# A change to a kernel

A Trainium2 kernel in raw Bass. Each change is traced through the code before it is run; then its result is given, and at the end why.

## The inputs

The reference program's inputs, by name, type and shape:

~~~text
x: float32 [3125, 64]
src: int32 [50000]
dst: int32 [50000]
edge_attr_64: float32 [50000, 64]
edge_type_8: int32 [50000]
edge_weight: float32 [50000]
L0_gnn_W1: float32 [128, 192]
L0_gnn_b1: float32 [128]
L0_gnn_W2: float32 [128, 384]
L0_gnn_b2: float32 [128]
L0_gnn_W3: float32 [64, 384]
L0_gnn_b3: float32 [64]
L1_gnn_W1: float32 [8, 64, 64]
L1_gnn_root1: float32 [64, 64]
L1_gnn_b1: float32 [64]
L1_gnn_W2: float32 [8, 64, 64]
L1_gnn_root2: float32 [64, 64]
L1_gnn_b2: float32 [64]
L2_gnn_W1: float32 [64, 64]
L2_gnn_b1: float32 [64]
L2_gnn_W2: float32 [64, 64]
L2_gnn_b2: float32 [64]
L3_gnn_W1_msg: float32 [128, 64]
L3_gnn_b1_msg: float32 [64]
L3_gnn_W1_app: float32 [128, 64]
L3_gnn_b1_app: float32 [64]
L3_gnn_W2_msg: float32 [128, 64]
L3_gnn_b2_msg: float32 [64]
L3_gnn_W2_app: float32 [128, 64]
L3_gnn_b2_app: float32 [64]
~~~

## The kernel

This version passes the check below. Parts that the changes do not touch are left out, as marked.

~~~python
from contextlib import ExitStack
import concourse.bass as bass
from concourse import mybir
FP32 = mybir.dt.float32
BF16 = mybir.dt.bfloat16
I32 = mybir.dt.int32
ALU = mybir.AluOpType
ACT = mybir.ActivationFunctionType
AX = mybir.AxisListType
P = 128
NODES = 3125
EDGES = 50000
F = 64
HID = 128
TYPES = 8
LN_EPS = 1e-5
SLOPE = 0.01
NB = -(-NODES // P)
FULLB = NODES // P
LASTN = NODES - FULLB * P
ROWS = NB * P
COLS = EDGES // P
TAIL = EDGES - COLS * P
EC = COLS + 1
SENT = NB * P
GRP = 8
RING = 4
TILES = -(-((EDGES + NB * (P - 1)) // P + 1) // (GRP * RING)) * GRP * RING
ITERS = TILES // (GRP * RING)
GPP = TILES // GRP
SLOTS = TILES * P
TILES_D = TILES + -(-(SLOTS - EDGES) // P)
META = 4
REC = META + F
SCOL = 15
SSTEPS = COLS // (2 * SCOL)
assert SSTEPS * 2 * SCOL == COLS
DCOL = 16
DSTEPS = TILES // (2 * DCOL)
assert DSTEPS * 2 * DCOL == TILES
MCH = 8
MT = TILES // MCH
PST = 10
PATCHES = -(-(TILES + NB * (NB - 1)) // (2 * PST)) * 2 * PST
PSTEPS = PATCHES // PST
PIN = 2 * PST
POUT = [2 * PST, PST]
PBANKS = 5
CBANKS = 2
CSETS = [GPP, PSTEPS - GPP]
assert CSETS[0] % 2 == CSETS[1] % 2 == 0 and CSETS[1] == GPP - 2
PH = PATCHES // 2
TK = 4
TQ = TILES // TK
BANK = 512
NG = 5
GB = NB // NG
assert NG * GB == NB
PASSES = (
# ... lines 60 to 62 left out
NPASS = len(PASSES)
GATHERS = [n for n, q in enumerate(PASSES) if not q.get("dense")]
DENSE = [n for n, q in enumerate(PASSES) if q.get("dense")]
ND = 6
CHB = 5
NCH = NB // CHB
TB = 5
PROJ = {
# ... lines 71 to 87 left out
def gnn_kernel(nc, a, out):
    ctx = ExitStack()
    with ctx:
        def sb(name, shape, dt=FP32):
            return ctx.enter_context(nc.sbuf_tensor(name, shape, dt))
        def sem(name):
            return ctx.enter_context(nc.semaphore(name))
        def dram(name, shape, dt=FP32):
            return nc.dram_tensor(name, shape, dt, kind="Internal").ap()
# ... lines 97 to 118 left out
        flat_sel = sel_ring[:, :, :, :].rearrange("p s g c -> p (s g c)")
# ... lines 120 to 124 left out
        big = sb("big", [P, NCH * CHB * P])
# ... lines 126 to 151 left out
        AEQ = (NB + 1) * TILES // 2
# ... lines 153 to 164 left out
        p_src, p_loc, p_keep = (area[:, o + n * PATCHES:o + (n + 1) * PATCHES] for n in range(3))
# ... lines 166 to 170 left out
        def nodes(name, d):
            return sb(name, [P, NB, d])
        x = nodes("x", F)
        xf = nodes("xf", HID)
        agg = nodes("agg", HID)
        h1 = area[:, 0:NB * HID].rearrange("p (b d) -> p b d", b=NB)
        hop = area[:, NB * HID:2 * NB * HID].rearrange("p (b d) -> p b d", b=NB)
        part = area[:, 2 * NB * HID:3 * NB * HID].rearrange("p (b d) -> p b d", b=NB)
        t64 = nodes("t64", F)
        r64 = nodes("r64", F)
        h64 = nodes("h64", F)
        def slots_of(t, n):
            return t[:, 0:n * P].rearrange("p (j c) -> p j c", j=n)
        flat_agg = agg[:, :, :].rearrange("p b d -> p (b d)")
        flat_xf = xf[:, :, :].rearrange("p b d -> p (b d)")
        flat_t64 = t64[:, :, :].rearrange("p b d -> p (b d)")
        to_rings = [slots_of(big[:, :], PIN), slots_of(flat_agg, PIN)]
        from_rings = [slots_of(flat_sel, PIN), slots_of(flat_xf, PIN)]
        patch_rings = [slots_of(flat_agg, POUT[0]), slots_of(flat_t64, POUT[1])]
        SUB = [range(0, 3), range(3, CHB)]
        turned_ring = area[:, 0:2 * 3 * P].rearrange("p (u c) -> p u c", u=2)
        xT = sb("xT", [P, 3, GB * P])
        mean = sb("mean", [P, NB])
        var = sb("var", [P, NB])
        std = sb("std", [P, NB])
        rstd = sb("rstd", [P, NB])
        cnt = sb("cnt", [P, NB])
        has = sb("has", [P, NB])
# ... lines 199 to 216 left out
        ps = ctx.enter_context(nc.psum_tensor("ps", [P, 8 * BANK], FP32))
# ... lines 218 to 222 left out
        sp_steps = sem("sp_steps")
# ... lines 224 to 254 left out
        chosen_read = sem("chosen_read")
        patches_ready = sem("patches_ready")
        to_near = sem("to_near")
        to_ready = sem("to_ready")
        from_made = sem("from_made")
        from_ready = sem("from_ready")
        patch_made = sem("patch_made")
        patch_summed = sem("patch_summed")
        ring_cleared = sem("ring_cleared")
        patch_stored = [[sem(f"patch_stored{k}_{j}") for j in range(POUT[k])] for k in range(2)]
        adj_in = [sem(f"adj_in{j}") for j in range(NCH)]
        adj_used = sem("adj_used")
        hop_in = sem("hop_in")
        table_stored = sem("table_stored")
        table_made = sem("table_made")
        acc_zeroed = sem("acc_zeroed")
        idx_ready = sem("idx_ready")
        gathered = [sem(f"gathered{k}") for k in range(RING)]
        sel_ready = sem("sel_ready")
# ... lines 274 to 290 left out
        def index_of(q):
            return row_typed if q.get("typed") else row_src
        edge_table = records_d.rearrange("(p t) r -> p t r", p=P)
        slot_table = records_s.rearrange("(p t) r -> p t r", p=P)
        FCOL = NB * F // REC
        filler = h64[:, :, :].rearrange("p b d -> p (b d)")[:, 0:FCOL * REC].rearrange("p (c r) -> p c r", r=REC)
        def fill_parts(n):
            return [(c, min(FCOL, n - c)) for c in range(0, n, FCOL)]
        S_USED = [16 * (SCOL * SSTEPS + 1), 16 * SCOL * SSTEPS]
        D_USED = [u + 16 * DCOL * DSTEPS for u in S_USED]
        N_EDGE_LOADS, N_WEIGHTS = 8, 29
        block = ctx.enter_context(nc.Block())
        @block.sync
        def _(sp):
# ... lines 305 to 310 left out
            def fill(table, n, done):
                for c, m in fill_parts(n):
                    sp.dma_start(table[:, c:c + m, :], filler[:, 0:m, :]).then_inc(done, 16)
# ... lines 314 to 338 left out
            def clear(matrix, i, h, done):
                for c in range(2):
                    sp.dma_start(matrix[bass.ds(i * (2 * P) + h * P, P), c * ROWS // 2:(c + 1) * ROWS // 2], zero)\
                        .then_inc(done, 16)
            def load_attr(i, h, first=False):
                if not first:
                    sp.wait_ge(scattered[h], 16 * SCOL * i)
                sp.dma_start(rec_ring[:, h, 0:SCOL, META:REC],
                             attr[:, bass.ds(i * 2 * SCOL + h * SCOL, SCOL), :]).then_inc(attr_in[h], 16)
                clear(adj, i, h, cleared)
            for h in range(2):
# ... lines 350 to 359 left out
            def load_chunks(table, c0):
                for c in range(MCH):
                    if c0 + c >= 2:
                        sp.wait_ge(chunk_used, c0 + c - 1)
                    sp.dma_start(chunk[c % 2], table[:, c * MT:(c + 1) * MT, :]).then_inc(chunk_in[c % 2], 16)
            load_chunks(slot_table, 0)
            def load_records(i, h):
                sp.wait_ge(scattered[h], i * (16 * DCOL) + S_USED[h])
                sp.dma_start(rec_ring[:, h, :, :], slot_table[:, bass.ds(i * 2 * DCOL + h * DCOL, DCOL), :])\
                    .then_inc(attr_in[h], 16)
                clear(adj_n, i, h, cleared_n)
# ... lines 371 to 374 left out
            sp.wait_ge(scattered[1], D_USED[1])
            load_chunks(edge_table, MCH)
            sp.wait_ge(patches_ready, 1)
            sp.wait_ge(cleared, 16 * 4 * SSTEPS)
            def store_patches(k, matrix, i, c0):
                _, at = nc.values_load_multi_w_load_instructions(
                    place_i[0:1, bass.ds(i * (2 * PST) + c0, PST)], engines=[mybir.EngineType.SP], min_val=0,
                    max_val=NB * P * ROWS + 2 * PST * P, skip_runtime_bounds_check_because="made from block numbers")
                for j in range(PST):
                    slot = (c0 + j) % POUT[k]
                    sp.wait_ge(patch_summed, i * (2 * PST) + (k * PATCHES + c0 + j + 1))
                    sp.sem_inc(sp_steps, 1)
                    sp.dma_start(bass.AP(tensor=matrix.tensor, offset=at[j], ap=[[ROWS, P], [1, P]]),
                                 patch_rings[k][:, slot, :]).then_inc(patch_stored[k][slot], 16)
            def all_stored(k):
                for stored in patch_stored[k]:
                    sp.wait_ge(stored, 16 * (PATCHES // POUT[k]))
            with sp.Fori(0, PSTEPS // 2) as i:
                for h in range(2):
                    store_patches(0, adj, i, h * PST)
            all_stored(0)
            def load_matrix(n, matrix):
                with sp.Fori(0, NB) as b:
                    for j in range(NCH):
                        sp.wait_ge(adj_used, b * NCH + (NB * NCH * n + j + 1))
                        sp.dma_start(adj_ring[:, j, :], matrix[bass.ds(b * P, P), j * CHB * P:(j + 1) * CHB * P])\
                            .then_inc(adj_in[j], 16)
            for n in range(ND):
                load_matrix(n, adj)
            for g, n in enumerate(GATHERS):
# ... lines 405 to 419 left out
                if PASSES[n].get("attr"):
                    with sp.Fori(0, ITERS) as i:
                        for s in range(RING):
                            sp.wait_ge(summed, i * RING + (GPP * g + s + 1))
                            sp.dma_start(attr_ring[:, s, :, :],
                                         edge_table[:, bass.ds(i * (RING * GRP) + s * GRP, GRP), META:REC])\
                                .then_inc(att_loaded[s], 16)
            sp.wait_ge(table_made, len(GATHERS) + 1)
            sp.dma_start(out[0:FULLB * P, :].rearrange("(b p) f -> p b f", p=P), x[:, 0:FULLB, :]).then_inc(out_stored, 16)
            sp.dma_start(out[FULLB * P:NODES, :], x[0:LASTN, FULLB, :]).then_inc(out_stored, 16)
            sp.wait_ge(out_stored, 32)
        @block.gpsimd
        def _(pool):
# ... lines 433 to 435 left out
            def put(table, h, j):
                nc.gpsimd.indirect_dma_start(
                    out=table, out_offset=bass.IndirectOffsetOnAxis(ap=slot_ring[:, h, j:j + 1], axis=0),
                    in_=rec_ring[:, h, j, :], in_offset=None).then_inc(scattered[h], 16)
            pool.wait_ge(filled_s, 16 * len(fill_parts(TILES)))
            with pool.Fori(0, SSTEPS) as i:
                for h in range(2):
# ... lines 443 to 450 left out
            pool.wait_ge(ranked, 2)
            pool.wait_ge(filled_d, 16 * len(fill_parts(TILES_D)))
            a0 = [16 * (SSTEPS + 1), 16 * SSTEPS]
            with pool.Fori(0, DSTEPS) as i:
                for h in range(2):
# ... lines 456 to 458 left out
                    for j in range(DCOL):
                        put(records_d, h, j)
            nc.gpsimd.iota(p_iota_i, pattern=[[1, PATCHES]], base=0, channel_multiplier=0).then_inc(iota_made, 1)
            pool.wait_ge(iota_made, 5)
            nc.gpsimd.iota(p_iota_i, pattern=[[0, PSTEPS // 2], [P, 2 * PST]], base=NB * P * ROWS, channel_multiplier=0)\
# ... lines 464 to 484 left out
        def _(pe):
# ... lines 486 to 502 left out
            def choose(lhs):
                for m, t in enumerate(lhs):
                    for h in range(2):
                        for k in range(TK):
                            last = nc.tensor.matmul(ps[:, (2 * m + h) * BANK:(2 * m + h) * BANK + PH],
                                                    ones[0:TQ, :] if t is None else t[:, k, :],
                                                    member[:, k, h * PH:(h + 1) * PH], start=k == 0, stop=k + 1 == TK)
                last.then_inc(chosen, 1)
            choose([src_t, shift_t, loc_t, w_t])
            pe.wait_ge(chosen_read, 1)
            choose([tile_t, None])
            pe.wait_ge(patches_ready, 1)
            def patches(k, i, w, c0, bank0, banks, first=False):
                pe.wait_ge(to_ready, i * (w // PST) + (k * PSTEPS + c0 // PST + 1))
                pe.wait_ge(from_ready, i * (w // PST) + (k * PSTEPS + c0 // PST + 1))
                for j in range(PST):
                    if not (first and j < banks):
                        pe.wait_ge(patch_summed, i * w + (k * PATCHES + c0 + j + 1 - banks))
                    b0 = (bank0 + j % banks) * BANK
                    slot = (c0 + j) % PIN
                    nc.tensor.matmul(ps[:, b0:b0 + P], to_rings[k][:, slot, :], from_rings[k][:, slot, :],
                                     start=True, stop=True, skip_group_check=True).then_inc(patch_made, 1)
            patches(0, 0, 2 * PST, 0, 0, PBANKS, first=True)
            patches(0, 0, 2 * PST, PST, 0, PBANKS)
            with pe.Fori(1, PSTEPS // 2) as i:
                for h in range(2):
                    patches(0, i, 2 * PST, h * PST, 0, PBANKS)
            pe.wait_ge(patch_summed, PATCHES)
            pe.wait_ge(weights_in, 16 * N_WEIGHTS)
            def zero_acc(n):
                q = PASSES[n]
                banks = -(-NB * (HID if q.get("dense") else F) // BANK)
                for k in range(banks):
                    last = nc.tensor.matmul(ps[:, k * BANK:(k + 1) * BANK], zeros[:, 0:P], zeros[:, :],
                                            start=True, stop=False, skip_group_check=True)
                last.then_inc(acc_zeroed, 1)
                if n == 0:
                    for free, m in ((summed, RING), (adj_used, NCH), (ct_used, 2), (ct_ready, 2)):
                        nc.tensor.matmul(ps[:, 0:1], zeros[:, 0:P], zeros[:, 0:1],
                                         start=False, stop=False, skip_group_check=True).then_inc(free, m)
            def close_pass():
                nc.tensor.matmul(ps[:, 0:1], zeros[:, 0:P], zeros[:, 0:1],
                                 start=False, stop=False, skip_group_check=True).then_inc(acc_done, 1)
            def turned_pass(n, of):
                m = DENSE.index(n)
# ... lines 548 to 550 left out
                def turn(i, k, u):
                    j, sub = u // 2, SUB[u % 2]
                    before = (r0 + k) * 2 * NCH + u
                    if u % 2 == 0:
                        pe.wait_ge(adj_in[j], i * (16 * TB) + 16 * (NB * m + k + 1))
                    pe.wait_ge(ct_ready, i * (TB * 2 * NCH) + (before + 1))
                    pe.sem_inc(pe_steps, 1)
                    for q, c in enumerate(sub):
                        last = nc.tensor.transpose(ps[:, (TB + u % 2) * BANK + q * P:(TB + u % 2) * BANK + (q + 1) * P],
                                                   adj_ring[:, j, c * P:(c + 1) * P], ident[:, :])
                    last.then_inc(ct_turned, 1)
                def multiply(i, k, u):
                    j, sub = u // 2, SUB[u % 2]
                    if u == 0:
                        pe.wait_ge(row_saved, i * TB + (r0 + k + 1))
                    pe.wait_ge(ct_ready, i * (TB * 2 * NCH) + ((r0 + k) * 2 * NCH + u + 3))
                    for q, c in enumerate(sub):
                        last = nc.tensor.matmul(ps[:, k * BANK:k * BANK + P], turned_ring[:, u % 2, q * P:(q + 1) * P],
                                                of[:, j * CHB + c, :], start=u == 0 and q == 0,
                                                stop=u + 1 == 2 * NCH and q + 1 == len(sub), skip_group_check=True)
                    last.then_inc(ct_used, 1)
                    if u % 2:
                        pe.sem_inc(adj_used, 1)
# ... lines 574 to 598 left out
            def sum_group(n, i, s):
                q = PASSES[n]
                d = F
                g = GPP * GATHERS.index(n)
                _, at = nc.values_load_multi_w_load_instructions(
                    blk64[0:1, bass.ds(i * (RING * GRP) + s * GRP, GRP)], engines=[mybir.EngineType.PE],
                    min_val=0, max_val=(NB - 1) * d, skip_runtime_bounds_check_because="blocks are 0..24")
                if q.get("attr"):
                    l0 = GPP * (n - (NPASS - 2))
                    pe.wait_ge(att_relu, i * RING + (l0 + s + 1))
                else:
                    pe.wait_ge(gathered[s], i * (16 * GRP) + 16 * GRP * (ITERS * GATHERS.index(n) + 1))
                pe.wait_ge(sel_ready, i * RING + (g + s + 1))
                for j in range(GRP):
                    rhs = (relu_ring if q.get("attr") else msg_ring)[:, s, j * d:(j + 1) * d]
                    last = nc.tensor.matmul(ps[:, bass.ds(at[j], d)], sel_ring[:, s, j, :], rhs,
                                            start=False, stop=False, skip_group_check=True)
                last.then_inc(summed, 1)
            def turn_attr(l, i, s, first=False):
                n = NPASS - 2 + l
                pe.wait_ge(att_loaded[s], i * 16 + 16 * (ITERS * l + 1))
                if not first:
                    pe.wait_ge(att_ready, i * RING + (GPP * l + s))
                pe.sem_inc(pe_steps, 1)
                for j in range(GRP):
                    last = nc.tensor.transpose(ps[0:F, ATT0 + j * P:ATT0 + (j + 1) * P], attr_ring[:, s, j, :], ident[:, :])
                last.then_inc(att_turned, 1)
            def project_attr(l, i, s, first=False):
                pe.wait_ge(att_ready, i * RING + (GPP * l + s + 1))
                if not first:
                    pe.wait_ge(att_added, i * RING + (GPP * l + s))
                m0 = MSG0 + BANK * (s % 2)
                for j in range(GRP):
                    last = nc.tensor.matmul(ps[:, m0 + j * F:m0 + (j + 1) * F], attrT[:, j * P:(j + 1) * P],
                                            w_msge[l][:, :], start=True, stop=True, skip_group_check=True)
                last.then_inc(att_projected, 1)
            def run_pass(n):
# ... lines 636 to 638 left out
                if q.get("attr"):
                    l = n - (NPASS - 2)
                    turn_attr(l, 0, 0, first=(l == 0))
                    project_attr(l, 0, 0, first=(l == 0))
                    def steps(i, last=False):
                        for s in range(RING):
                            more = not (last and s == RING - 1)
                            ni, ns = (i, s + 1) if s + 1 < RING else (i + 1, 0)
                            if more:
                                turn_attr(l, ni, ns)
                            sum_group(n, i, s)
                            if more:
                                project_attr(l, ni, ns)
                    with pe.Fori(0, ITERS - 1) as i:
                        steps(i)
                    steps(ITERS - 1, last=True)
                else:
                    m = GATHERS.index(n)
                    def steps(i, last=False):
                        for s in range(RING):
                            if not (last and m == 1 and s >= RING - 2):
                                patches(1, i, RING * PST, (GPP * m + s) * PST, 4, CBANKS)
                            sum_group(n, i, s)
                    with pe.Fori(0, ITERS - 1) as i:
                        steps(i)
                    steps(ITERS - 1, last=True)
                close_pass()
            def project(name, inputs, weights, bias=None, weights2=None):
                q = PROJ[name]
                d = q["d"]
                pitch = 256 if d == 3 * F else d
                for g in range(NG):
                    m = q["index"] * NG + g
                    for k, (of, kd) in enumerate(zip(inputs, q["k"])):
# ... lines 673 to 680 left out
                        last.then_inc(turned, 1)
                    pe.wait_ge(turned_sb, q["tr0"] + (g + 1) * len(q["k"]))
                    if m:
                        pe.wait_ge(product_out, m)
# ... lines 685 to 696 left out
            def flat(t):
                return t[:, :, :].rearrange("p k n -> p (k n)")
# ... lines 699 to 732 left out
        def _(act):
            def make_records(i, h, waited, n=SCOL):
                c = bass.ds(i * (2 * SCOL) + h * SCOL, n)
                if waited is not None:
                    act.wait_ge(scattered[h], waited)
                for w, t in enumerate((src_i, dst_i, ew, typ_i)):
                    nc.scalar.copy(rec_ring[:, h, 0:n, w], t[:, c])
                nc.scalar.copy(slot_ring[:, h, 0:n], slot_i[0][:, c]).then_inc(slots_ready, 1)
# ... lines 741 to 748 left out
            act.wait_ge(patches_ready, 1)
            def select_to(k, i, w, c0, first=False):
                h = c0 // PST % 2
                if not first:
                    act.wait_ge(patch_made, i * w + (k * PATCHES + c0 - PST))
                for j in range(PST):
                    nc.scalar.activation(to_rings[k][:, h * PST + j, :], iota_f[:, :], ACT.Abs,
                                         bias=p_loc[:, bass.ds(i * w + (c0 + j), 1)]).then_inc(to_near, 1)
                act.wait_ge(to_near, i * w + (k * PATCHES + c0 + PST))
                t = to_rings[k][:, h * PST:(h + 1) * PST, :]
                nc.scalar.activation(t, t, ACT.Relu, bias=1.0, scale=-1.0).then_inc(to_ready, 1)
# ... lines 760 to 764 left out
            def count_pass(m):
                with act.Fori(0, CSETS[m] // 2) as i:
                    for h in range(2):
                        select_to(1, i, 2 * PST, (m * CSETS[0] + h) * PST)
            def turned_out(m):
                t0 = 2 * NCH * NB * m
                with act.Fori(0, NB) as b:
                    for u in range(2 * NCH):
                        act.wait_ge(ct_turned, b * (2 * NCH) + (t0 + u + 1))
                        act.wait_ge(ct_used, b * (2 * NCH) + (t0 + u + 1))
                        n = len(SUB[u % 2]) * P
                        nc.scalar.copy(turned_ring[:, u % 2, 0:n], ps[:, (TB + u % 2) * BANK:(TB + u % 2) * BANK + n]).then_inc(ct_ready, 1)
            def turn_out(name):
                q = PROJ[name]
                for g in range(NG):
                    for k, kd in enumerate(q["k"]):
                        t = q["tr0"] + g * len(q["k"]) + k
                        m = q["index"] * NG + g
                        act.wait_ge(turned, t + 1)
                        if m:
                            act.wait_ge(product, m)
                        nc.scalar.copy(xT[0:kd, k, :], ps[0:kd, TR0:TR0 + GB * P]).then_inc(turned_sb, 1)
            def make_std(n):
                act.wait_ge(var_made, n)
                nc.scalar.activation(std[:, :], var[:, :], ACT.Sqrt).then_inc(std_made, 1)
            def attr_out(l, i, s, first=False):
                act.wait_ge(att_turned, i * RING + (GPP * l + s + 1))
                if not first:
                    act.wait_ge(att_projected, i * RING + (GPP * l + s))
                nc.scalar.copy(attrT, ps[0:F, ATT0:ATT0 + GRP * P]).then_inc(att_ready, 1)
            def attr_pass(l):
                attr_out(l, 0, 0, first=(l == 0))
                def steps(i, last=False):
                    for s in range(RING):
                        act.wait_ge(att_added, i * RING + (GPP * l + s + 2))
                        nc.scalar.activation(relu_ring[:, s, :], relu_ring[:, s, :], ACT.Relu).then_inc(att_relu, 1)
                        if not (last and s == RING - 1):
                            ni, ns = (i, s + 1) if s + 1 < RING else (i + 1, 0)
                            attr_out(l, ni, ns)
                with act.Fori(0, ITERS - 1) as i:
                    steps(i)
                steps(ITERS - 1, last=True)
# ... lines 807 to 829 left out
        def _(dve):
            done = [0]
            def step(ins):
                ins.then_inc(dve_step, 1)
                done[0] += 1
                dve.wait_ge(dve_step, done[0])
# ... lines 836 to 858 left out
            def rank(k, n):
                eq = eq_all[:, 0:(NB + 1) * n].rearrange("p (b c) -> p b c", c=n)
                cum = cum_all[:, 0:(NB + 1) * n].rearrange("p (b c) -> p b c", c=n)
                with dve.Fori(0, NB + 1) as b:
                    v.tensor_scalar(eq[:, bass.ds(b, 1), :].rearrange("p a c -> p (a c)"), blk_f[:, 0:n],
                                    iota_f[:, bass.ds(b, 1)], None, ALU.is_equal).then_inc(dve_step, 1)
                    dve.wait_ge(dve_step, b + (done[0] + 1))
                    row = eq[:, bass.ds(b, 1), :].rearrange("p a c -> p (a c)")
# ... lines 867 to 887 left out
            def tile_blocks():
                step(v.memset(tblk[:, :], 0.0))
                for b in range(1, NB):
                    step(v.scalar_tensor_tensor(tblk[:, :], tile0_f[:, :], start[0:1, b:b + 1], tblk[:, :],
                                                ALU.is_ge, ALU.add))
                step(v.tensor_scalar(blk64[:, :], tblk[:, :], float(F), None, ALU.mult))
            def split_ids(ids, n=TILES):
                step(v.tensor_copy(low_i[:, 0:n], ids))
                step(v.tensor_scalar(blk_i[:, 0:n], low_i[:, 0:n], 7, None, ALU.logical_shift_right))
                step(v.tensor_scalar(low_i[:, 0:n], low_i[:, 0:n], P - 1, None, ALU.bitwise_and))
            def rows_of(to):
                v.scalar_tensor_tensor(to, low_i[:, :], float(NB), blk_i[:, :], ALU.mult, ALU.add)
            def place_of(to, ids):
                step(v.tensor_scalar(to, blk_i[:, :], float(NB - 1), float(-P), ALU.min, ALU.mult))
                step(v.tensor_tensor(to, ids, to, ALU.add))
# ... lines 903 to 938 left out
            v.engine_nop().then_inc(blocks_made, 1)
            def banks(m):
                return ps[0:TQ, m * BANK:(m + 1) * BANK].rearrange("p (k c) -> p k c", k=TK)
            dve.wait_ge(tiles_turned, 1)
# ... lines 943 to 970 left out
            def two(t):
                return t.rearrange("p (h c) -> p h c", h=2)
            def chosen_at(m):
                return ps[:, 2 * m * BANK:2 * (m + 1) * BANK].rearrange("p (h c) -> p h c", h=2)[:, :, 0:PH]
# ... lines 975 to 985 left out
            r = slice(0, 1)
            step(v.scalar_tensor_tensor(two(p_tmp)[r], chosen_at(0)[r], float(P * ROWS), two(p_trash)[r],
                                        ALU.mult, ALU.subtract))
            step(v.scalar_tensor_tensor(p_tmp[r], p_blk[r], float(P), p_tmp[r], ALU.mult, ALU.add))
            step(v.tensor_scalar(p_blk[r, 0:PATCHES - 1], p_keep[r, 1:PATCHES], -1.0, 1.0, ALU.mult, ALU.add))
            step(v.memset(p_blk[r, PATCHES - 1:PATCHES], 1.0))
            step(v.scalar_tensor_tensor(p_blk[r], p_id[r], 0.0, p_blk[r], ALU.is_lt, ALU.mult))
            step(v.tensor_tensor(p_tmp[r], p_tmp[r], p_blk[r], ALU.mult))
            step(v.tensor_tensor(place_i[:, :], p_tmp[r], p_trash[r], ALU.add))
            step(v.memset(patch_rings[0], 0.0))
            v.engine_nop().then_inc(patches_ready, 1)
            iota_set = iota_f[:, :].unsqueeze(1).to_broadcast([P, PST, P])
            def select_from(k, i, w, c0):
                h = c0 // PST % 2
                places = p_src[:, bass.ds(i * w + c0, PST)].unsqueeze(2).to_broadcast([P, PST, P])
                v.tensor_tensor(from_rings[k][:, h * PST:(h + 1) * PST, :], iota_set, places, ALU.is_equal)\
                    .then_inc(from_made if k == 0 else from_ready, 1)
            def join_patches(k, i, w, c0, bank0, banks, first=False):
                for j in range(PST):
                    n = k * PATCHES + c0 + j
                    slot = (c0 + j) % POUT[k]
                    dve.wait_ge(patch_made, i * w + (n + 1))
                    if not first:
                        dve.wait_ge(patch_stored[k][slot], i * (16 * w // POUT[k]) + 16 * ((c0 + j) // POUT[k]))
                    if not (first and n == 0):
                        dve.wait_ge(patch_summed, i * w + n)
                    b0 = (bank0 + j % banks) * BANK
                    v.scalar_tensor_tensor(patch_rings[k][:, slot, :], patch_rings[k][:, (slot - 1) % POUT[k], :],
                                           p_keep[:, bass.ds(i * w + (c0 + j), 1)], ps[:, b0:b0 + P],
                                           ALU.mult, ALU.add).then_inc(patch_summed, 1)
            for h in range(2):
                select_from(0, 0, 2 * PST, h * PST)
            for h in range(2):
                join_patches(0, 0, 2 * PST, h * PST, 0, PBANKS, first=True)
                select_from(0, 1, 2 * PST, h * PST)
            with dve.Fori(1, PSTEPS // 2 - 1) as i:
                for h in range(2):
                    join_patches(0, i, 2 * PST, h * PST, 0, PBANKS)
                    select_from(0, i, 2 * PST, (h + 2) * PST)
            for h in range(2):
                join_patches(0, PSTEPS // 2 - 1, 2 * PST, h * PST, 0, PBANKS)
            dve.wait_ge(patch_summed, PATCHES)
            dve.wait_ge(x_in, 32)
            step(v.memset(xf[:, :, F:HID], 0.0))
            step(v.tensor_copy(xf[:, :, 0:F], x[:, :, :]))
            v.engine_nop().then_inc(hop_in, 1)
            def prepare(n, i, s):
                q = PASSES[n]
                g = GPP * GATHERS.index(n) + s
                c0 = i * (RING * GRP) + s * GRP
                dve.wait_ge(summed, i * RING + (g + 1))
                v.tensor_copy(idx_ring[:, s, :], index_of(q)[:, bass.ds(c0, GRP)]).then_inc(idx_ready, 1)
                places = loc_dst[:, bass.ds(c0, GRP)].unsqueeze(2).to_broadcast([P, GRP, P])
                v.tensor_tensor(sel_ring[:, s, :, :], iota_f[:, :].unsqueeze(1).to_broadcast([P, GRP, P]), places,
                                ALU.is_equal).then_inc(sel_ready, 1)
            def run_pass(n):
                if PASSES[n].get("attr"):
                    l = n - (NPASS - 2)
                    prepare(n, 0, 0)
                    prepare(n, 0, 1)
                    def steps(i, last=False):
                        for s in range(RING):
                            if not (last and s >= RING - 2):
                                ni, ns = (i, s + 2) if s + 2 < RING else (i + 1, s + 2 - RING)
                                prepare(n, ni, ns)
                            dve.wait_ge(gathered[s], i * (16 * GRP) + 16 * GRP * (ITERS * GATHERS.index(n) + 1))
                            dve.wait_ge(att_projected, i * RING + (GPP * l + s + 1))
                            m0 = MSG0 + BANK * (s % 2)
                            v.tensor_tensor(relu_ring[:, s, :], ps[:, m0:m0 + GRP * F], msg_ring[:, s, 0:GRP * F],
                                            ALU.add).then_inc(att_added, 1)
                    with dve.Fori(0, ITERS - 1) as i:
                        steps(i)
                    steps(ITERS - 1, last=True)
                else:
                    m = GATHERS.index(n)
                    if m == 0:
                        dve.wait_ge(cleared_n, 16 * 4 * DSTEPS)
                        step(v.memset(patch_rings[1], 0.0))
                        for h in range(2):
                            select_from(1, 0, 2 * PST, h * PST)
                    prepare(n, 0, 0)
                    prepare(n, 0, 1)
                    def steps(i, last=False):
                        for s in range(RING):
                            if not (last and s >= RING - 2):
                                ni, ns = (i, s + 2) if s + 2 < RING else (i + 1, s + 2 - RING)
                                prepare(n, ni, ns)
                            if last and m == 1 and s >= RING - 2:
                                continue
                            c0 = (GPP * m + s) * PST
                            join_patches(1, i, RING * PST, c0, 4, CBANKS)
                            if not (last and m == 1):
                                select_from(1, i, RING * PST, c0 + 2 * PST)
                    with dve.Fori(0, ITERS - 1) as i:
                        steps(i)
                    steps(ITERS - 1, last=True)
                dve.wait_ge(acc_done, n + 1)
            def sums(n):
                return ps[:, 0:NB * F].rearrange("p (b d) -> p b d", d=F)
            def dense_sums(c=0, d=F):
                return ps[:, 0:NB * HID].rearrange("p (b d) -> p b d", d=HID)[:, :, c:c + d]
            def drain_products(name, post):
                q = PROJ[name]
                d = q["d"]
                pitch = 256 if d == 3 * F else d
                for g in range(NG):
                    dve.wait_ge(product, q["index"] * NG + g + 1)
                    b = slice(g * GB, (g + 1) * GB)
                    first = ps[:, 0:GB * pitch].rearrange("p (b d) -> p b d", d=pitch)[:, :, 0:d]
                    second = ps[:, SECOND0:SECOND0 + GB * F].rearrange("p (b d) -> p b d", d=F)
                    post(b, first, second).then_inc(product_out, 1)
            def wide_of(t, n=F):
                return t.unsqueeze(2).to_broadcast([P, NB, n])
            def layernorm(z, n):
                step(v.tensor_reduce(mean[:, :], z, AX.X, ALU.add))
                step(v.tensor_scalar(mean[:, :], mean[:, :], 1.0 / F, None, ALU.mult))
                step(v.tensor_tensor(z, z, wide_of(mean[:, :]), ALU.subtract))
                step(v.tensor_tensor(x[:, :, :], z, z, ALU.mult))
                step(v.tensor_reduce(var[:, :], x[:, :, :], AX.X, ALU.add))
                v.tensor_scalar(var[:, :], var[:, :], 1.0 / F, LN_EPS, ALU.mult, ALU.add).then_inc(var_made, 1)
                dve.wait_ge(std_made, n)
                step(v.reciprocal(rstd[:, :], std[:, :]))
                step(v.tensor_tensor(x[:, :, :], z, wide_of(rstd[:, :]), ALU.mult))
            def signal(s):
                v.engine_nop().then_inc(s, 1)
            def leaky(to):
                def post(b, first, second):
                    step(v.tensor_copy(to[:, b, :], first))
                    return v.scalar_tensor_tensor(to[:, b, :], to[:, b, :], SLOPE, to[:, b, :], ALU.mult, ALU.max)
                return post
            def along(t):
                return t[:, :].unsqueeze(1).to_broadcast([P, GB, F])
            def relational(k):
                def post(b, first, second):
                    v.tensor_tensor(r64[:, b, :], second, along(b_root[k]), ALU.add)
                    return v.tensor_copy(wide[:, b, :], first)
                return post
            def hyper(b, first, second):
                return v.tensor_copy(agg[:, b, 0:F], first[:, :, 0:F])
            def message(k):
                def post(b, first, second):
                    v.tensor_tensor(t64[:, b, :], first[:, :, 0:F], along(b_msg[k]), ALU.add)
                    return v.tensor_tensor(r64[:, b, :], first[:, :, F:HID], along(b_app[k]), ALU.add)
                return post
            def inverse_degree(k, counts):
                step(v.tensor_copy(cnt[:, :], counts))
                v.tensor_scalar(has[:, :], cnt[:, :], 1.0, None, ALU.min)
                step(v.tensor_scalar(inv[k][:, :], cnt[:, :], 1.0, None, ALU.max))
                step(v.reciprocal(inv[k][:, :], inv[k][:, :]))
                step(v.tensor_tensor(inv[k][:, :], inv[k][:, :], has[:, :], ALU.mult))
            v.engine_nop().then_inc(att_added, 1)
            def saved(n):
                dve.wait_ge(acc_saved, n)
# ... lines 1139 to 1160 left out
            def split(b, first, second):
                v.tensor_copy(part[:, b, :], first[:, :, 0:2 * F])
                return v.tensor_copy(agg[:, b, 0:F], first[:, :, 2 * F:3 * F])
# ... lines 1164 to 1183 left out
            signal(proj_in)
            drain_products("rgcn2", relational(1))
            signal(table_made)
            run_pass(7)
            v.tensor_tensor(h64[:, :, :], sums(7), r64[:, :, :], ALU.add).then_inc(acc_saved, 1)
            dve.wait_ge(acc_saved, 8)
            step(v.tensor_tensor(h64[:, :, :], h64[:, :, :], x[:, :, :], ALU.add))
            layernorm(h64[:, :, :], 2)
            signal(proj_in)
            v.memset(agg[:, :, F:F + 1], 1.0)
            v.memset(agg[:, :, F + 1:HID], 0.0)
            drain_products("hyper1", hyper)
            dve.wait_ge(product_out, 6 * NG)
            signal(hop_in)
            for k in range(2):
                n = 8 + 2 * k
                if k == 0:
                    v.engine_nop().then_inc(row_saved, TB)
                with dve.Fori(0, NB // TB) as i:
                    for b in range(TB):
                        dve.wait_ge(ct_used, i * (2 * NCH * TB) + (2 * NCH * (NB * k + b + 1) + 2))
                        v.tensor_copy(xf[:, bass.ds(i * TB + b, 1), :].rearrange("p a d -> p (a d)"),
                                      ps[:, b * BANK:b * BANK + P]).then_inc(row_saved, 1)
                dve.wait_ge(row_saved, TB + NB * (k + 1))
                if k == 0:
# ... lines 1209 to 1231 left out
            def applied(kept, to):
                def post(b, first, second):
                    step(v.tensor_tensor(r64[:, b, :], first[:, :, 0:F], r64[:, b, :], ALU.add))
                    return v.scalar_tensor_tensor(to[:, b, :], r64[:, b, :], 0.0, kept[:, b, :], ALU.max, ALU.add)
                return post
# ... lines 1237 to 1246 left out
            drain_products("app2", applied(h64, h64))
            dve.wait_ge(product_out, NG * len(PROJ))
            step(v.tensor_tensor(h64[:, :, :], h64[:, :, :], x[:, :, :], ALU.add))
            layernorm(h64[:, :, :], 4)
            signal(table_made)
def kernel(**inputs):
# ... lines 1253 to 1255 left out
    def arr(name):
        return np.ascontiguousarray(inputs[name])
# ... lines 1258 to 1277 left out
    for name, v in arrays.items():
        feeds["in_" + name] = v
        aps[name] = nc.dram_tensor("in_" + name, v.shape, mybir.dt.from_np(v.dtype), kind="ExternalInput").ap()
    out = nc.dram_tensor("out_0", (NODES, F), FP32, kind="ExternalOutput").ap()
# ... lines 1282 to 1285 left out
~~~

## The check

Each version is built for the chip and then run in the instruction-level simulator with its race detector on. The run must end, and the outputs must be finite and agree with the reference within bounds. A version can fail by a data race, a semaphore race, a deadlock, NaN or inf, wrong values, a read of memory that it has not written, or a refusal by the build. The simulator fills memory that was never written with NaN and refuses most reads of bytes that still belong to an earlier tile.

## Change 1, to the kernel above

~~~diff
--- before.py
+++ after.py
@@ -43,10 +43,9 @@
 PST = 10
 PATCHES = -(-(TILES + NB * (NB - 1)) // (2 * PST)) * 2 * PST
 PSTEPS = PATCHES // PST
-PIN = 2 * PST
-POUT = [2 * PST, PST]
-PBANKS = 5
-CBANKS = 2
+PSLOTS = 2 * PST
+PBANK0 = [0, 4]
+PBANKS = [5, 4]
 CSETS = [GPP, PSTEPS - GPP]
 assert CSETS[0] % 2 == CSETS[1] % 2 == 0 and CSETS[1] == GPP - 2
 PH = PATCHES // 2
@@ -184,9 +183,12 @@
         flat_agg = agg[:, :, :].rearrange("p b d -> p (b d)")
         flat_xf = xf[:, :, :].rearrange("p b d -> p (b d)")
         flat_t64 = t64[:, :, :].rearrange("p b d -> p (b d)")
-        to_rings = [slots_of(big[:, :], PIN), slots_of(flat_agg, PIN)]
-        from_rings = [slots_of(flat_sel, PIN), slots_of(flat_xf, PIN)]
-        patch_rings = [slots_of(flat_agg, POUT[0]), slots_of(flat_t64, POUT[1])]
+        to_rings = [slots_of(big[:, :], PSLOTS), slots_of(flat_agg, PSLOTS)]
+        from_rings = [slots_of(flat_sel, PSLOTS), slots_of(flat_xf, PSLOTS)]
+        patch_rings = [[flat_agg[:, j * P:(j + 1) * P] for j in range(PSLOTS)],
+                       [flat_t64[:, j * P:(j + 1) * P] for j in range(PST)]
+                       + [t[:, j * P:(j + 1) * P] for t in (flat_agg, flat_xf) for j in range(PSLOTS, NB)]]
+        assert len(patch_rings[1]) == PSLOTS
         SUB = [range(0, 3), range(3, CHB)]
         turned_ring = area[:, 0:2 * 3 * P].rearrange("p (u c) -> p u c", u=2)
         xT = sb("xT", [P, 3, GB * P])
@@ -261,7 +263,7 @@
         patch_made = sem("patch_made")
         patch_summed = sem("patch_summed")
         ring_cleared = sem("ring_cleared")
-        patch_stored = [[sem(f"patch_stored{k}_{j}") for j in range(POUT[k])] for k in range(2)]
+        patch_stored = [[sem(f"patch_stored{k}_{h}") for h in range(2)] for k in range(2)]
         adj_in = [sem(f"adj_in{j}") for j in range(NCH)]
         adj_used = sem("adj_used")
         hop_in = sem("hop_in")
@@ -381,14 +383,15 @@
                     place_i[0:1, bass.ds(i * (2 * PST) + c0, PST)], engines=[mybir.EngineType.SP], min_val=0,
                     max_val=NB * P * ROWS + 2 * PST * P, skip_runtime_bounds_check_because="made from block numbers")
                 for j in range(PST):
-                    slot = (c0 + j) % POUT[k]
-                    sp.wait_ge(patch_summed, i * (2 * PST) + (k * PATCHES + c0 + j + 1))
-                    sp.sem_inc(sp_steps, 1)
+                    slot = (c0 + j) % PSLOTS
+                    if j % (PST // 2) == 0:
+                        sp.wait_ge(patch_summed, i * (2 * PST) + (k * PATCHES + c0 + j + PST // 2))
+                        sp.sem_inc(sp_steps, 1)
                     sp.dma_start(bass.AP(tensor=matrix.tensor, offset=at[j], ap=[[ROWS, P], [1, P]]),
-                                 patch_rings[k][:, slot, :]).then_inc(patch_stored[k][slot], 16)
+                                 patch_rings[k][slot]).then_inc(patch_stored[k][c0 // PST % 2], 16)
             def all_stored(k):
                 for stored in patch_stored[k]:
-                    sp.wait_ge(stored, 16 * (PATCHES // POUT[k]))
+                    sp.wait_ge(stored, 16 * (PATCHES // 2))
             with sp.Fori(0, PSTEPS // 2) as i:
                 for h in range(2):
                     store_patches(0, adj, i, h * PST)
@@ -512,21 +515,21 @@
             pe.wait_ge(chosen_read, 1)
             choose([tile_t, None])
             pe.wait_ge(patches_ready, 1)
-            def patches(k, i, w, c0, bank0, banks, first=False):
+            def patches(k, i, w, c0, first=False):
                 pe.wait_ge(to_ready, i * (w // PST) + (k * PSTEPS + c0 // PST + 1))
                 pe.wait_ge(from_ready, i * (w // PST) + (k * PSTEPS + c0 // PST + 1))
                 for j in range(PST):
-                    if not (first and j < banks):
-                        pe.wait_ge(patch_summed, i * w + (k * PATCHES + c0 + j + 1 - banks))
-                    b0 = (bank0 + j % banks) * BANK
-                    slot = (c0 + j) % PIN
-                    nc.tensor.matmul(ps[:, b0:b0 + P], to_rings[k][:, slot, :], from_rings[k][:, slot, :],
+                    if j % 2 == 0 and not (first and j < 2 * PBANKS[k]):
+                        pe.wait_ge(patch_summed, i * w + (k * PATCHES + c0 + j + 2 - 2 * PBANKS[k]))
+                    at = (PBANK0[k] + (c0 + j) // 2 % PBANKS[k]) * BANK + j % 2 * P
+                    slot = (c0 + j) % PSLOTS
+                    nc.tensor.matmul(ps[:, at:at + P], to_rings[k][:, slot, :], from_rings[k][:, slot, :],
                                      start=True, stop=True, skip_group_check=True).then_inc(patch_made, 1)
-            patches(0, 0, 2 * PST, 0, 0, PBANKS, first=True)
-            patches(0, 0, 2 * PST, PST, 0, PBANKS)
+            patches(0, 0, 2 * PST, 0, first=True)
+            patches(0, 0, 2 * PST, PST)
             with pe.Fori(1, PSTEPS // 2) as i:
                 for h in range(2):
-                    patches(0, i, 2 * PST, h * PST, 0, PBANKS)
+                    patches(0, i, 2 * PST, h * PST)
             pe.wait_ge(patch_summed, PATCHES)
             pe.wait_ge(weights_in, 16 * N_WEIGHTS)
             def zero_acc(n):
@@ -657,7 +660,7 @@
                     def steps(i, last=False):
                         for s in range(RING):
                             if not (last and m == 1 and s >= RING - 2):
-                                patches(1, i, RING * PST, (GPP * m + s) * PST, 4, CBANKS)
+                                patches(1, i, RING * PST, (GPP * m + s) * PST)
                             sum_group(n, i, s)
                     with pe.Fori(0, ITERS - 1) as i:
                         steps(i)
@@ -992,7 +995,7 @@
             step(v.scalar_tensor_tensor(p_blk[r], p_id[r], 0.0, p_blk[r], ALU.is_lt, ALU.mult))
             step(v.tensor_tensor(p_tmp[r], p_tmp[r], p_blk[r], ALU.mult))
             step(v.tensor_tensor(place_i[:, :], p_tmp[r], p_trash[r], ALU.add))
-            step(v.memset(patch_rings[0], 0.0))
+            step(v.memset(patch_rings[0][-1], 0.0))
             v.engine_nop().then_inc(patches_ready, 1)
             iota_set = iota_f[:, :].unsqueeze(1).to_broadcast([P, PST, P])
             def select_from(k, i, w, c0):
@@ -1000,30 +1003,31 @@
                 places = p_src[:, bass.ds(i * w + c0, PST)].unsqueeze(2).to_broadcast([P, PST, P])
                 v.tensor_tensor(from_rings[k][:, h * PST:(h + 1) * PST, :], iota_set, places, ALU.is_equal)\
                     .then_inc(from_made if k == 0 else from_ready, 1)
-            def join_patches(k, i, w, c0, bank0, banks, first=False):
+            def join_patches(k, i, w, c0, first=False):
+                if not first:
+                    dve.wait_ge(patch_stored[k][c0 // PST % 2], i * (16 * w // 2) + 16 * PST * (c0 // PSLOTS))
                 for j in range(PST):
                     n = k * PATCHES + c0 + j
-                    slot = (c0 + j) % POUT[k]
-                    dve.wait_ge(patch_made, i * w + (n + 1))
-                    if not first:
-                        dve.wait_ge(patch_stored[k][slot], i * (16 * w // POUT[k]) + 16 * ((c0 + j) // POUT[k]))
+                    slot = (c0 + j) % PSLOTS
+                    if j % 2 == 0:
+                        dve.wait_ge(patch_made, i * w + (n + 2))
                     if not (first and n == 0):
                         dve.wait_ge(patch_summed, i * w + n)
-                    b0 = (bank0 + j % banks) * BANK
-                    v.scalar_tensor_tensor(patch_rings[k][:, slot, :], patch_rings[k][:, (slot - 1) % POUT[k], :],
-                                           p_keep[:, bass.ds(i * w + (c0 + j), 1)], ps[:, b0:b0 + P],
+                    at = (PBANK0[k] + (c0 + j) // 2 % PBANKS[k]) * BANK + j % 2 * P
+                    v.scalar_tensor_tensor(patch_rings[k][slot], patch_rings[k][slot - 1],
+                                           p_keep[:, bass.ds(i * w + (c0 + j), 1)], ps[:, at:at + P],
                                            ALU.mult, ALU.add).then_inc(patch_summed, 1)
             for h in range(2):
                 select_from(0, 0, 2 * PST, h * PST)
             for h in range(2):
-                join_patches(0, 0, 2 * PST, h * PST, 0, PBANKS, first=True)
+                join_patches(0, 0, 2 * PST, h * PST, first=True)
                 select_from(0, 1, 2 * PST, h * PST)
             with dve.Fori(1, PSTEPS // 2 - 1) as i:
                 for h in range(2):
-                    join_patches(0, i, 2 * PST, h * PST, 0, PBANKS)
+                    join_patches(0, i, 2 * PST, h * PST)
                     select_from(0, i, 2 * PST, (h + 2) * PST)
             for h in range(2):
-                join_patches(0, PSTEPS // 2 - 1, 2 * PST, h * PST, 0, PBANKS)
+                join_patches(0, PSTEPS // 2 - 1, 2 * PST, h * PST)
             dve.wait_ge(patch_summed, PATCHES)
             dve.wait_ge(x_in, 32)
             step(v.memset(xf[:, :, F:HID], 0.0))
@@ -1060,7 +1064,7 @@
                     m = GATHERS.index(n)
                     if m == 0:
                         dve.wait_ge(cleared_n, 16 * 4 * DSTEPS)
-                        step(v.memset(patch_rings[1], 0.0))
+                        step(v.memset(patch_rings[1][-1], 0.0))
                         for h in range(2):
                             select_from(1, 0, 2 * PST, h * PST)
                     prepare(n, 0, 0)
@@ -1073,7 +1077,7 @@
                             if last and m == 1 and s >= RING - 2:
                                 continue
                             c0 = (GPP * m + s) * PST
-                            join_patches(1, i, RING * PST, c0, 4, CBANKS)
+                            join_patches(1, i, RING * PST, c0)
                             if not (last and m == 1):
                                 select_from(1, i, RING * PST, c0 + 2 * PST)
                     with dve.Fori(0, ITERS - 1) as i:
~~~

### Trace

1. The diff, hunk by hunk.
 - Constants: PIN, POUT and CBANKS go. PSLOTS=20, PBANK0=[0,4], PBANKS=[5,4] come in.
 - Rings: `patch_rings` become lists of slots. For k=0 they are agg blocks 0..19. For k=1 they are t64 blocks 0..9, agg blocks 20..24 and xf blocks 20..24.
 - Semaphores: `patch_stored[k]` has two entries, one per half.
 - SP `store_patches`: one wait per five stores, fewer `sp_steps` increments, new slot expression; `all_stored` has a new total.
 - PE `patches`: two patches per bank, one wait per pair, new bank formula; call sites follow.
 - DVE: the memsets cover only slot -1. `join_patches` waits for stores once per step and for products once per pair.

2. Constants. NB=25, TILES=416, ITERS=13, GPP=52, PATCHES=1020, PSTEPS=102, CSETS=[52,50]. The k=1 list has 10+5+5=20 slots, so its assert holds. t64 has 1600 columns and slots 0..9 use 1280. agg and xf have 3200 columns, and block 24 ends at 3200. No new storage is allocated.

3. Does PE overwrite a bank that DVE still reads? For k=0 the pair number modulo 5 is used. One i adds 10 pairs, so leaving i out of the bank formula is harmless. For k=1, w=40 adds 20 pairs per i, and 20 % 4 = 0; m=1 begins at pair 260, also 0 modulo 4. The wait is `c0 + j + 2 - 2 * PBANKS[k]`. For k=0, c0=10, j=0 it is 2, so patches 0 and 1 have been joined before patch 10 enters bank 0. For k=1, local patch 8 waits for 1020+2, and the final pair 1018/1019 waits for 1020+1012. The first four pairs of k=1 are behind PE's earlier `patch_summed` wait for `PATCHES`; every other wait covers exactly the previous pair in that bank.

4. Does DVE read patch j while PE writes patch j+1 into the same bank? For even j DVE waits for `n + 2`, so both are finished before the first read. PE returns to the bank only after both are summed. The second matmul's start flag clears bits and not data, as the Trainium skill's PSUM page states, so columns 0..127 keep their product. Bank sharing holds.

5. Are banks 6 and 7 free during the two gather passes with patches? The sums take 1600 columns, banks 0..3. TR0, SECOND0 and the message banks are defined in lines left out. If TR0 lies there, PE waits `turned_sb` after ACT's copy before it multiplies, and later patches follow in PE program order. The return direction depends on `project` lines left out and gives no finding.

6. Store counts. Each step adds 160 to its half. k=0, i=1, half 0 waits for 160, exactly the ten stores of i=0. A middle k=1 trip, i=6, s=2, m=0, waits for 6*320+160=2080, which is 13 earlier steps of half 0. The last step of m=1 is i=12, c0=530, half 1: 12*320+160*26=8000, which is 50 steps of ten. `all_stored` asks for 16*510=8160=51*160. All agree.

7. Can one semaphore shared by ten DMAs be met by the wrong increments? The stores that could add to the half need `patch_summed` from joins that follow DVE's wait. So the total issued at that point equals the awaited value, and the wait needs every increment. This avoids the partial-completion trap that the DMA page of the Trainium skill describes for DMAs sharing a semaphore.

8. SP waits for j+5 patches at j=0 and j=5, then sends five. Each source slot is complete. At most five joins later it proceeds, and DVE needs only the previous use of the half. PE at j=8 of a k=1 step waits for c0+2 sums, while DVE already has the pairs it needs. No cycle appears. `sp_steps` has no printed waiter.

9. First reads. Slot 0 reads `patch_rings[k][slot - 1]`, index -1, which is slot 19 and is zeroed by the remaining memset under `step`. Slot j otherwise reads slot j-1, just written, behind `patch_summed` at n. No unwritten slot is read.

10. Who else touches the new k=1 slots? The k=1 input rings take agg 0..19 and xf 0..19, so blocks 20..24 are disjoint from them. The remaining question is what happens after pass 7. Patches 1010..1019 are step 101, half 1, slots 10..19. Slots 10..14 are agg blocks 20..24, read by SP's DMA for patches 1010..1014.

11. DVE's path after that last join is printed. The joins of i=12, s=1 finish; s=2,3 hit `continue`; then come `dve.wait_ge(acc_done, n + 1)`, the h64 add, `dve.wait_ge(acc_saved, 8)`, `layernorm(h64[:, :, :], 2)`, `signal(proj_in)`, and then `v.memset(agg[:, :, F:F + 1], 1.0)` and `v.memset(agg[:, :, F + 1:HID], 0.0)`. These write columns 64..127 of every agg block, 20..24 included. The last `patch_stored[1]` value that DVE awaited is 8000, which excludes the final 160.

12. Does another wait imply those DMA reads are over? `acc_done` comes from PE, which waits on gathers, selections and patch sums. `acc_saved` is DVE's own. `std_made` comes from ACT, whose printed waits there are on DVE and PE. Pass 7's table store and its gathers do not depend on patches 1010..1014 having been stored. `all_stored(1)` could run on SP, but no printed DVE wait before the memset takes a signal from it. Before the change the k=1 output ring lay wholly in t64, so agg needed only the PE reads of `to_rings[1]` finished, and `patch_made` gave that. The new placement adds a DMA reader of agg without a matching wait. A DMA's data read is finished only when its semaphore says so.

13. The xf part, slots 15..19, is next written by DVE's row copies in a turned pass whose `adj_in` comes from SP. That may be ordered behind all stores in lines left out. It is not needed for the finding. `drain_products("hyper1", hyper)` also writes agg blocks 20..24 columns 0..63, with waits only on `product`.

14. Weighing: bank pairing, counts, initial contents and progress all close. The open place is agg blocks 20..24: DMA reads for patches 1010..1014 against the memsets after pass 7, with no printed edge on any schedule. In time the stores probably finish long before, so values would likely be right, but a detector that judges by ordering should report a data race. The remaining doubt is an ordering through unseen ACT or pool lines. The forecast is a data race.

Verdict before the run: it fails with a data race (chance of passing: 16 in 100).

### Result

The version failed with a data race.

~~~text
RaceCondition: Single-core race (core 0)
WRITE(agg) without proper synchronization with prior op READ(agg) that updates patch_stored1_1 to 8016, but this WRITE only waited on patch_stored1_1 >= 8000. The prior op is SDMA packets on HWDGE queue of SP (qSPDynamicHW) engines 0,1,2,3,4,5,6,7,8,9,10,11,12,13,14,15 (#3033 on engine 0).
Prior Instruction I-971 :  SP DMACopy out=[dt.float32@adj_n_set:R[SP_tmp_969][[3200, 128], [1, 128]], R64[SP_bcreg1_lo:SP_bcreg1_hi]] in=[dt.float32@agg_set+2560:[[3200, 128], [1, 128]], R64[SP_bcreg1_lo:SP_bcreg1_hi]] queue=qSPDynamicHW mode=Copy oob_is_err=True cce_op=AluOpType.bypass single_packet=False ant_dge_precooked=True  update:S[patch_stored1_1]+=16
Current Instruction I-11018 : DVE Memset out=[dt.float32@agg_set+64:[[3200, 128], [128, 25]]] mode=Const constant=1065353216 
~~~

## Trying a fix

Steps 10 and 11 found it: `agg_set+2560` is block 20, slot 10, so the SP store I-971 is patch 1010, raising `patch_stored1_1` to 8016. DVE's memset I-11018 rests on 8000. Both halves must reach 8160 first; that also covers the later `xf` writes.

~~~diff
--- before.py
+++ after.py
@@ -1195,4 +1195,6 @@
             layernorm(h64[:, :, :], 2)
             signal(proj_in)
+            for stored in patch_stored[1]:
+                dve.wait_ge(stored, 16 * (PATCHES // 2))
             v.memset(agg[:, :, F:F + 1], 1.0)
             v.memset(agg[:, :, F + 1:HID], 0.0)
~~~

Each half receives 510 increments of 16, so 8160 counts every store and orders all DMA reads before both memsets, the `hyper1` drain and the row copies into `xf`. All sums are already made, and SP had issued patch 1010, so the remaining stores need nothing later from DVE and no deadlock is expected. The remaining risk is a fault in the later passes, which the failing run never reached. Chance of passing: 88 in 100.

The patched version passed the check.

The run confirms that the added waits close the reported race and that no deadlock or later fault follows in the simulator; the patched version was not run on a chip. It is a cure. "Both halves must reach 8160 first" is too strong: the last stores of half 0 read slots 0..9, in `t64`, so the memsets need only `patch_stored[1][1]`. That those stores need nothing later from DVE rested partly on left-out lines.

## Why change 1 failed

The deciding rule is in the Trainium skill's DMA page: only the full completion count shows that a DMA has finished. The joins' own reuse waits stop one use short of it. In the passing kernel the `k=1` output ring lay wholly in `t64`, so no patch store read `agg` at this point.

On a chip nothing printed orders the pair either. A late store would copy memset values into `adj_n`. The work in between makes that unlikely, and it was not run.

The trace in hindsight. Step 11 decided it, with the last awaited value and the memset at `F:F + 1`. Step 10 named the right slots, and step 12 asked whether any other wait closes the gap. The last sentence of step 12 is too strict: within one ring, a later packet's write comes after an earlier packet's read, so the completion of a later DMA can also show that the read is over, if it covers every ring that the store used. No such order reaches DVE before the memsets in the printed lines. Recounted, 2080, 8000, 8160, 1020+1012 and the slot counts agree with the code.

The result settles step 14's doubt about an ordering through unseen ACT or Pool lines: the checker found none. Step 5 (`project`, bank definitions) and step 13 (`xf` blocks 20..24) rested on left-out lines. The pass of the patched version raises no fault there in the simulator, and its added wait also covers the stores from `xf` before the later row copies.

To carry over. When a DMA's source ring is moved into spare blocks of another buffer, find every writer that touches those blocks after the loop and check that it is ordered after the final stores' reads. A wait for their full count gives that order, whether the writer makes it itself or another engine makes it and then signals the writer.
